# A change to a kernel

A Trainium2 kernel in raw Bass. Each change is traced through the code before it is run; then its result is given, and at the end why.

## The inputs

The reference program's inputs, by name, type and shape:

~~~text
L0_attn_x: float32 [8, 512, 128]
L0_attn_Wq: float32 [128, 128]
L0_attn_bq: float32 [128]
L0_attn_Wk: float32 [128, 8]
L0_attn_bk: float32 [8]
L0_attn_Wv: float32 [128, 8]
L0_attn_bv: float32 [8]
L0_attn_Wo: float32 [128, 128]
L0_attn_bo: float32 [128]
L0_ffn_Wqkv: float32 [6, 128, 3072]
L0_ffn_q_scale: float32 [6, 64]
L0_ffn_k_scale: float32 [6, 64]
L0_ffn_Wo: float32 [6, 1024, 128]
L0_ffn_ln_g: float32 [6, 128]
L0_ffn_ln_b: float32 [6, 128]
L0_ffn_W1: float32 [6, 128, 682]
L0_ffn_b1: float32 [6, 682]
L0_ffn_W2: float32 [6, 341, 128]
L0_ffn_b2: float32 [6, 128]
~~~

## The kernel

This version passes the check below. Parts that the changes do not touch are left out, as marked.

~~~python
from contextlib import ExitStack
import numpy as np
import concourse.bass as bass
from concourse.bass import OrderedEngineSet
from concourse import mybir
from concourse.alu_op_type import AluOpType as ALU
ACT = mybir.ActivationFunctionType
AX = mybir.AxisListType
F32 = mybir.dt.float32
F32R = mybir.dt.float32r
BF16 = mybir.dt.bfloat16
I32 = mybir.dt.int32
P = 128
B, S, D = 8, 512, 128
TILES = S // P
MQA_H, MQA_D = 16, 8
DEPTH, H, DH = 6, 16, 64
INNER = H * DH
WINDOW = 32
FF = int(D * 4 * 2 / 3)
FC = -(-FF // P)
FR = FF - (FC - 1) * P
BIAS_ROW = 96
QK_SCALE = 8.0
MASKED = -1e30
LOWEST = -3e38
LN_EPS = 1e-5
L2_EPS2 = 1e-24
class Events:
    def __init__(self, semaphore, per, ahead=1):
        self.sem, self.per, self.credit = semaphore, per, per * ahead
    def at(self, k, cycle):
        return cycle * self.per + (self.credit + k)
# ... lines 34 to 42 left out
    both = lambda a, b: np.concatenate([a, b], -1)
# ... lines 44 to 46 left out
AHEAD = 6
SLOTS = 32
GROUPS = MQA_H * SLOTS // P
PER_GROUP = MQA_H // GROUPS
HEADS = B * MQA_H
QKV_W = D + 2 * MQA_D
SCORE_SCALE = float(np.float32(1.0) / np.sqrt(np.float32(MQA_D)))
FILLS = 3
QUERIES_AT = (8, 11, 12, 15)
SUM_STATISTICS_AT = (6, 8, 9, 10)
PROB_AT = {0: 0, 1: 512, 3: 896, 2: 1024}
PROB_BANKS = ((0,), (1, 3), (2,))
PROBS_W = 1280
NO_SCORES = HEADS - AHEAD
FIRST_STEP, LAST_STEP = -MQA_H, HEADS + 2 * MQA_H + 6
PIECES = ("q0", "q1", "k0", "k1", "v0", "v1")
HIGH_AT = (129, 130, 137, 138, 141, 142)
LAST_BUT_TWO = B - 3
LOW_AT = {HEADS + 12: (0, 1), HEADS + MQA_H + 12: (2,), HEADS + 2 * MQA_H: (3, 4)}
IN_TAIL = sum(len(pieces) for pieces in LOW_AT.values())
TURN_AT = (2, 6, 10, 14)
def at_least(eng, semaphore, n):
    if n > 0:
        eng.wait_ge(semaphore, n)
def steps():
    for n in range(FIRST_STEP, LAST_STEP):
        yield n, n // MQA_H, n % MQA_H
def batch_of(b):
    return 0 <= b < B
def fills(m):
    if not 0 <= m < HEADS:
        return ()
    return (3, FILLS * m), (2, FILLS * m + 1), (1, FILLS * m + 2)
def columns_of_piece(i):
    return slice(i * (INNER // 2), (i + 1) * (INNER // 2))
def mqa_stage(nc, c, semaphore, weights, x_in, credits, ready, kept, of_layer, tables_in, residual):
    with ExitStack() as ctx:
        def sb(name, shape, dt=F32):
            return ctx.enter_context(nc.sbuf_tensor(name, shape, dt))
        def bank(name):
            return ctx.enter_context(nc.psum_tensor(name, [P, 512], F32))
        def sem(name):
            return semaphore("a_" + name)
        x_tok, xT = c["x_tok"], c["xT"]
        ident, ident_bf, ones = c["ident"], c["ident_bf"], c["ones"]
        mask_qk, masked = sb("a_mask_qk", [P, S]), sb("a_masked", [P, FILLS * S])
        wqkv = sb("a_wqkv", [P, QKV_W])
        wo = sb("a_wo", [P, D])
        bias_in, bias_hi = sb("a_bias_in", [2, QKV_W + D]), sb("a_bias_hi", [2, QKV_W + D], F32R)
        bias, ones_r, minus_row = sb("a_bias", [P, QKV_W + D], F32R), sb("a_ones_r", [P, P], F32R), sb("a_minus_row", [2, 1])
        stat6, stat = sb("a_stat6", [P, 3, TILES, 6]), sb("a_stat", [P, 3, B, TILES, 2])
        var, rstd = sb("a_varb", [P, 3, B, TILES]), sb("a_rstdb", [P, 3, B, TILES])
        xn, xnT = sb("a_xnb", [P, TILES, D]), sb("a_xnTb", [P, S])
        qa = [sb(f"a_qa{p}", [P, TILES, MQA_H, SLOTS], F32R) for p in range(2)]
        ka = sb("a_ka", [P, TILES, PER_GROUP, SLOTS], F32R)
        va = [sb(f"a_va{p}", [P, TILES, SLOTS]) for p in range(2)]
        qT0 = sb("a_qT0", [P, GROUPS, S], F32R)
# ... lines 104 to 109 left out
        recip = sb("a_recipb", [P, GROUPS, TILES, PER_GROUP])
        attn, attnT = sb("a_attnb", [P, TILES, D]), sb("a_attnTb", [P, S])
        o, y = sb("a_ob", [P, TILES, D]), sb("a_yb", [P, TILES, D])
        score = [bank("a_score0"), bank("a_score1")]
        scoreT = [bank("a_scoreT0"), bank("a_scoreT1"), bank("a_scoreT2")]
        near, out_bank, values = bank("a_near"), bank("a_out_bank"), bank("a_values")
        pvT = values[:, :].rearrange("p (t h s) -> p t h s", t=TILES, h=PER_GROUP)
        tables = sb("a_tables", [P, 4, TILES, DH])
# ... lines 118 to 121 left out
        w_loaded, wo_loaded, stored, spread = sem("w_loaded"), sem("wo_loaded"), sem("stored"), sem("spread")
        no_rows, bias_done, zeroed, selected, padded, v_ones = sem("no_rows"), sem("bias"), sem("zeroed"), sem("selected"), sem("padded"), sem("v_ones")
        stats_done = [sem(f"stats{k}") for k in range(3)]
        var_done = [sem(f"var{k}") for k in range(3)]
# ... lines 126 to 136 left out
        oT_full, oT_done, proj_full, proj_done = sem("oT_full"), sem("oT"), sem("proj_full"), sem("proj")
        o_done, x2_done, y_done, yT_full, yT_done = sem("o"), sem("x2"), sem("y"), sem("yT_full"), sem("yT")
        block = ctx.enter_context(nc.Block())
        @block.sync
        def _(sp):
            def load_x(b):
                sp.dma_start(x_tok[:, b * TILES:(b + 1) * TILES, :],
                             x_in[b].rearrange("(t p) d -> p t d", p=P)).then_inc(x_loaded[min(b, 1)], 16)
# ... lines 145 to 153 left out
            for b in range(1, B):
                load_x(b)
            sp.dma_start(wo[:, :], weights["Wo"]).then_inc(wo_loaded, 16)
            for e in credits:
                sp.sem_inc(e.sem, e.credit)
# ... lines 159 to 171 left out
            def load_scales(layer):
                at_least(sp, turned_by, 4 * (DEPTH - 1 - layer))
                sp.dma_start(qs[:, :], of_layer["q_scale"][layer:layer + 1].broadcast_to([P, DH])).then_inc(tables_loaded, 16)
                sp.dma_start(ks[:, :], of_layer["k_scale"][layer:layer + 1].broadcast_to([P, DH])).then_inc(tables_loaded, 16)
            def store_turns(layer):
                sp.wait_ge(turned_by, 4 * (DEPTH - layer))
                sp.dma_start(kept["turns"][layer], ready["turns"][:, :, :, :].rearrange("p k t d -> p (k t d)"))\
                    .then_inc(turns_stored, 16)
# ... lines 180 to 192 left out
        def _(pool):
            pool.wait_ge(zeroed, 1)
            step = [0]
            def select(out, pattern, compare, base, fill, channel):
                nc.gpsimd.affine_select(out=out, in_=out, compare_op=compare, fill=fill, base=base,
                                        pattern=pattern, channel_multiplier=channel).then_inc(selected, 1)
                step[0] += 1
# ... lines 200 to 204 left out
            def inverse_deviation(norm, b):
                pool.wait_ge(var_done[norm], b + 1)
                nc.gpsimd.tensor_tensor(rstd[:, norm, b, :], var[:, norm, b, :], c["minus_half"][:, 0:TILES],
                                        ALU.pow).then_inc(rstd_done[norm], 1)
            def normal_tile(norm, b, out, in_, t):
                return nc.gpsimd.tensor_scalar(out, in_, stat[:, norm, b, t, 0:1], rstd[:, norm, b, t:t + 1],
                                               ALU.subtract, ALU.mult)
            def normal_input(b, tiles):
                pool.wait_ge(rstd_done[0], b + 1)
                at_least(pool, xnT_full, b)
                for t in tiles:
                    nc_op = normal_tile(0, b, xn[:, t, :], x_tok[:, b * TILES + t, :], t)
                    if t == TILES - 1:
                        nc_op.then_inc(xn_done, 1)
            def normal_output(b, tiles):
                pool.wait_ge(rstd_done[1], b + 1)
                for t in tiles:
                    last = normal_tile(1, b, o[:, t, :], o[:, t, :], t)
                    if t == TILES - 1:
                        last.then_inc(o_done, 1)
            def add_output(b):
                pool.wait_ge(o_done, b + 1)
                four = x_tok[:, b * TILES:(b + 1) * TILES, :]
                nc.gpsimd.tensor_tensor(four, four, o[:, :, :], ALU.add).then_inc(x2_done, 1)
            def normal_sum(b, tiles):
                pool.wait_ge(rstd_done[2], b + 1)
                at_least(pool, yT_full, b)
                for t in tiles:
                    last = normal_tile(2, b, y[:, t, :], x_tok[:, b * TILES + t, :], t)
                    if t == TILES - 1:
                        last.then_inc(y_done, 1)
            def no_maxima(b):
                at_least(pool, t2_full, GROUPS * (b - 1))
                nc.gpsimd.memset(qa[b % 2][:, :, :, 24:26].bitcast(F32), 0.0).then_inc(no_max, 1)
            def high_again(b, u):
                pool.wait_ge(hi_done, 2 * b + u + 1)
                two = slice(2 * u, 2 * u + 2)
                nc.gpsimd.tensor_copy(qa[b % 2][:, two, :, 16:24], qa[b % 2][:, two, :, 0:8].bitcast(F32))\
                    .then_inc(again_done, 1)
            def spread_keys(b, i):
                pool.wait_ge(k_flat_done, b + 1)
                at_least(pool, st_full, 3 * MQA_H * (b - 1))
                nc.gpsimd.tensor_scalar(kT[b % 2][:, i, :], k_flat[:, :], own_rows[:, i:i + 1], None,
                                        ALU.mult).then_inc(keys_done, 1)
            def causal(n):
                tile = probs[:, (n // PER_GROUP) % 2, n % PER_GROUP, :]
                for k, (at, every) in enumerate(((0, 512), (896, P))):
                    pool.wait_ge(exp_done, 3 * n + k + 2)
                    two = tile[:, at:at + 2 * every].rearrange("p (a q) -> p a q", a=2)[:, :, 0:P]
                    last = nc.gpsimd.affine_select(out=two, in_=two, compare_op=ALU.is_ge, fill=0.0, base=0,
                                                   pattern=[[0, 2], [1, P]], channel_multiplier=-1)
                last.then_inc(causal_done, 1)
            def negated_maxima(group):
                b, g = group // GROUPS, group % GROUPS
                heads = slice(g * PER_GROUP, (g + 1) * PER_GROUP)
                pool.wait_ge(s_max, PER_GROUP * FILLS * (group + 1))
                pool.wait_ge(q_full, group + 1)
                nc.gpsimd.tensor_scalar(qa[b % 2][:, :, heads, 24], row_max[:, :, heads], -1.0, None,
                                        ALU.mult).then_inc(m_hi, 1)
                pool.wait_ge(m_hi, group + 1)
                nc.gpsimd.tensor_tensor(qa[b % 2][:, :, heads, 25], row_max[:, :, heads],
                                        qa[b % 2][:, :, heads, 24].bitcast(F32), ALU.add).then_inc(m_done, 1)
            def rotation_table(layer, n):
                turn = DEPTH - 1 - layer
                if n == 0:
                    at_least(pool, turns_stored, 16 * turn)
                    pool.wait_ge(tables_loaded, 16 * 4 + 32 * (turn + 1))
                scale = qs if n < 2 else ks
                nc.gpsimd.tensor_tensor(ready["turns"][:, n, :, :], tables[:, n, :, :],
                                        scale[:, :].unsqueeze(1).broadcast_to([P, TILES, DH]), ALU.mult).then_inc(turned_by, 1)
            for n, b, h in steps():
                if 0 <= n < HEADS:
# ... lines 277 to 329 left out
        def _(pe):
            user = {}
            def take(bank_, used):
                if bank_ in user:
                    at_least(pe, *user[bank_])
                user[bank_] = used
            def turned(out, sources, full):
                for t, source in enumerate(sources):
                    last = nc.tensor.transpose(out[:, t * P:(t + 1) * P], source, ident[:, :])
                last.then_inc(full, 1)
# ... lines 340 to 355 left out
            def scoresT(n, k):
                b, g, i = n // MQA_H, n % MQA_H // PER_GROUP, n % PER_GROUP
                at_least(pe, exp_done, 3 * (n - 1) + k + 1)
                if k == 0 and i == 0:
                    pe.wait_ge(t2_done, GROUPS * b + g + 1)
                at = 0
                for kt in PROB_BANKS[k]:
                    width = S - kt * P
                    last = nc.tensor.matmul(scoreT[k][:, at:at + width], kT[b % 2][:, i, kt * P:(kt + 1) * P],
                                            qT1[:, g, kt * P:S], start=True, stop=True)
                    at += width
                last.then_inc(st_full, 1)
            def weighted_values(group, tiles):
                if 0 in tiles:
                    pe.wait_ge(causal_done, PER_GROUP * (group + 1))
                    at_least(pe, attn_done, group)
                for kt in tiles:
                    for i in range(PER_GROUP):
                        last = nc.tensor.matmul(values[32 * i:32 * i + 32, kt * P:S], va[group // GROUPS % 2][:, kt, :],
                                                probs[:, group % 2, i, PROB_AT[kt]:PROB_AT[kt] + S - kt * P],
                                                start=(kt == 0), stop=(kt == TILES - 1))
                if TILES - 1 in tiles:
                    last.then_inc(pv_full, 1)
            def turn_values(group):
                pe.wait_ge(pv_done, group + 1)
                turned(values, [pv[:, t * P:(t + 1) * P] for t in range(TILES)], pvT_full)
            def stacked(b, g):
                return [qa[b % 2][:, t, g * PER_GROUP:(g + 1) * PER_GROUP, :].bitcast(F32).rearrange("p r s -> p (r s)")
                        for t in range(TILES)]
            def turn_with_max(group):
                pe.wait_ge(m_done, group + 1)
                take("near", (t2_done, group + 1))
                turned(near, stacked(group // GROUPS, group % GROUPS), t2_full)
            def turn_xn(b):
                pe.wait_ge(xn_done, b + 1)
                take("near", (xnT_done, b + 1))
                turned(near, [xn[:, t, :] for t in range(TILES)], xnT_full)
            def project(b, u):
                pe.wait_ge(xnT_done, b + 1)
                take("near", (lo_done, 2 * b + u + 1))
                if b == 0:
                    pe.wait_ge(w_loaded, 16 * 7)
                    pe.wait_ge(bias_done, 2)
                out = near[:, 0:2 * QKV_W].rearrange("p (t n) -> p t n", t=2)
                nc.tensor.matmul(out, ones_r[:, :], bias[:, 0:QKV_W].unsqueeze(1).broadcast_to([P, 2, QKV_W]),
                                 start=True, stop=False, skip_group_check=True)
                for t in (2 * u, 2 * u + 1):
                    last = nc.tensor.matmul(out[:, t % 2, :], xnT[:, t * P:(t + 1) * P], wqkv[:, :], start=False,
                                            stop=True, skip_group_check=True)
                last.then_inc(qkv_full, 1)
            def turn_keys(b):
                pe.wait_ge(lo_done, 2 * b + 2)
                take("near", (k_flat_done, b + 1))
                turned(near, [ka[:, t, :, :].bitcast(F32).rearrange("p r s -> p (r s)") for t in range(TILES)], k_full)
            def turn_queries(b, g):
                if g == 0:
                    pe.wait_ge(again_done, 2 * b + 2)
                    at_least(pe, no_max, b - 1)
                take("near", (q_done, GROUPS * b + g + 1))
                turned(near, stacked(b, g), q_full)
            def turn_attn(b):
                pe.wait_ge(attn_done, GROUPS * (b + 1))
                take("out", (oT_done, b + 1))
                turned(out_bank, [attn[:, t, :] for t in range(TILES)], oT_full)
            def project_out(b):
                if b == 0:
                    pe.wait_ge(wo_loaded, 16)
                take("out", (proj_done, b + 1))
                nc.tensor.matmul(out_bank[:, :].rearrange("p (t n) -> p t n", t=TILES), ones_r[:, :],
                                 bias[:, QKV_W:QKV_W + D].unsqueeze(1).broadcast_to([P, TILES, D]), start=True,
                                 stop=False, skip_group_check=True)
                for t in range(TILES):
                    last = nc.tensor.matmul(out_bank[:, t * P:(t + 1) * P], attnT[:, t * P:(t + 1) * P], wo[:, :],
                                            start=False, stop=True, skip_group_check=True)
                last.then_inc(proj_full, 1)
            def turn_y(b):
                pe.wait_ge(y_done, b + 1)
                take("out", (yT_done, b + 1))
                turned(out_bank, [y[:, t, :] for t in range(TILES)], yT_full)
            def between(n, b, h):
                group, i = n // PER_GROUP - 1, h % PER_GROUP
                new, old, oldest = b + 1, b - 1, b - 3
                if 0 <= group < B * GROUPS:
                    if i in (1, 2):
                        weighted_values(group, (0, 1) if i == 1 else (2, 3))
                    elif i == 3:
                        turn_values(group)
                if i == 2 and 0 <= group + 2 < B * GROUPS:
                    turn_with_max(group + 2)
                if batch_of(new):
                    if h == 0:
                        turn_xn(new)
                    elif h in (3, 4):
                        project(new, h - 3)
                    elif h == 7:
                        turn_keys(new)
                    elif h in QUERIES_AT:
                        turn_queries(new, QUERIES_AT.index(h))
                if batch_of(old):
                    if h == 8:
                        turn_attn(old)
                    elif h == 12:
                        project_out(old)
                if batch_of(oldest) and h == (4 if n < HEADS or oldest > LAST_BUT_TWO else 2):
                    turn_y(oldest)
            pe.wait_ge(selected, 1)
            for n, b, h in steps():
# ... lines 463 to 465 left out
                for k in range(3):
                    if k == 2:
                        between(n, b, h)
                    if 0 <= n < HEADS:
                        scoresT(n, k)
                    if k < len(ahead):
                        scores(n + AHEAD, *ahead[k])
        @block.scalar
        def _(act):
            def copy(out, in_):
                return nc.scalar.activation(out, in_, ACT.Copy)
            def exps(n, k):
                group, i = n // PER_GROUP, n % PER_GROUP
                at, width = ((0, 512), (512, 512), (1024, 256))[k]
                act.wait_ge(st_full, 3 * n + k + 1)
                if k == 0 and i == 0:
                    at_least(act, pv_full, group - 1)
                nc.scalar.activation(probs[:, group % 2, i, at:at + width], scoreT[k][:, 0:width], ACT.Exp,
                                     scale=SCORE_SCALE).then_inc(exp_done, 1)
            def turned_input(b):
                act.wait_ge(xnT_full, b + 1)
                at_least(act, qkv_full, 2 * b)
                copy(xnT[:, :], near[:, :]).then_inc(xnT_done, 1)
            def hi_parts(b, u):
                act.wait_ge(qkv_full, 2 * b + u + 1)
                if u == 0:
                    at_least(act, t2_full, GROUPS * (b - 1))
                    at_least(act, pv_full, GROUPS * (b - 1))
                    at_least(act, k_full, b)
                qkv = near[:, 0:2 * QKV_W].rearrange("p (t n) -> p t n", t=2)
                two = slice(2 * u, 2 * u + 2)
                q = qkv[:, :, 0:D].rearrange("p t (h d) -> p t h d", d=MQA_D)
                k = qkv[:, :, D:D + MQA_D].unsqueeze(2).broadcast_to([P, 2, PER_GROUP, MQA_D])
                copy(qa[b % 2][:, two, :, 0:8], q)
                copy(ka[:, two, :, 0:8], k)
                copy(ka[:, two, :, 8:16], k)
                copy(va[b % 2][:, two, 0:MQA_D], qkv[:, :, D + MQA_D:QKV_W]).then_inc(hi_done, 1)
            def keys_turned(b):
                act.wait_ge(k_full, b + 1)
                at_least(act, keys_done, PER_GROUP * b)
                copy(k_flat[:, :], near[:, :]).then_inc(k_flat_done, 1)
            def queries_turned(b, g):
                act.wait_ge(q_full, GROUPS * b + g + 1)
                at_least(act, s_full, PER_GROUP * FILLS * (GROUPS * (b - 1) + g + 1))
                copy(qT0[:, g, :], near[:, :]).then_inc(q_done, 1)
            def turned_with_max(group):
                act.wait_ge(t2_full, group + 1)
                at_least(act, st_full, 3 * PER_GROUP * (group - GROUPS + 1))
                copy(qT1[:, group % GROUPS, :], near[:, :]).then_inc(t2_done, 1)
            def values_group(group):
                act.wait_ge(pv_full, group + 1)
                at_least(act, pvT_full, group)
                copy(pv[:, :], values[:, :]).then_inc(pv_done, 1)
            def attn_turned(b):
                act.wait_ge(oT_full, b + 1)
                at_least(act, proj_full, b)
                copy(attnT[:, :], out_bank[:, :]).then_inc(oT_done, 1)
            def output(b):
                act.wait_ge(proj_full, b + 1)
                at_least(act, x2_done, b)
                copy(o[:, :, :].rearrange("p t d -> p (t d)"), out_bank[:, :]).then_inc(proj_done, 1)
            def output_turned(b):
                act.wait_ge(yT_full, b + 1)
                copy(xT[:, b, 1:S + 1], out_bank[:, :]).then_inc(yT_done, 1)
            act.wait_ge(zeroed, 1)
            nc.scalar.activation(c["exp_warm"][:, :], c["minus_half"][:, 0:1], ACT.Exp)
            def between(n, b, h):
                group = n // PER_GROUP - 1
                new, old, oldest = b + 1, b - 1, b - 3
                if h % PER_GROUP == 2:
                    if 0 <= group < B * GROUPS:
                        values_group(group)
                    if 0 <= group + 2 < B * GROUPS:
                        turned_with_max(group + 2)
                if batch_of(new):
                    if h == 0:
                        turned_input(new)
                    elif h in (3, 4):
                        hi_parts(new, h - 3)
                    elif h == 7:
                        keys_turned(new)
                    elif h in QUERIES_AT:
                        queries_turned(new, QUERIES_AT.index(h))
                if batch_of(old):
                    if h == 8:
                        attn_turned(old)
                    elif h == 12:
                        output(old)
                if batch_of(oldest) and h == 4:
                    output_turned(oldest)
            def split_high(i):
                act.wait_ge(weights_loaded, 64)
                copy(ready["hi"][:, columns_of_piece(i)], ready["in"][:, columns_of_piece(i)]).then_inc(split_hi, 1)
# ... lines 559 to 567 left out
        def _(dve):
# ... lines 569 to 576 left out
            nc.vector.memset(minus_row[:, :], -1.0)
            nc.vector.memset(bias[:, :].bitcast(F32), 0.0)
            nc.vector.memset(c["ones"][:, :], 1.0).then_inc(zeroed, 1)
            dve.wait_ge(zeroed, 1)
            nc.vector.memset(minus_row[0:1, :], 0.0).then_inc(no_rows, 1)
            nc.vector.tensor_copy(ones_r[:, :], c["ones"][:, :])
            def other_constants():
                nc.vector.memset(c["mean_of"][:, :], 1.0 / D)
                nc.vector.memset(c["guess_bias"][:, :], GUESS_BIAS)
                nc.vector.memset(c["three"][:, :], 3.0 + GUESS_ERROR)
                nc.vector.memset(c["twelve"][:, :], 12.0)
                nc.vector.memset(c["mask_win"][0:WINDOW, :], 0.0)
                nc.vector.memset(c["mask_first"][0:WINDOW, :], 0.0).then_inc(zeroed, 1)
            def statistics(norm, b, tiles, t):
                last = nc.vector.bn_stats(stat6[:, norm, t, :], tiles[t])
                if t == TILES - 1:
                    last.then_inc(stats_done[norm], 1)
            def variance(norm, b):
                dve.wait_ge(stats_done[norm], 2 * b + 1)
                for t in range(TILES):
                    last = nc.vector.bn_aggr(stat[:, norm, b, t, :], stat6[:, norm, t, :])
                last.then_inc(stats_done[norm], 1)
                dve.wait_ge(stats_done[norm], 2 * b + 2)
                nc.vector.tensor_scalar(var[:, norm, b, :], stat[:, norm, b, :, 1], LN_EPS, None,
                                        ALU.add).then_inc(var_done[norm], 1)
            def split_biases():
                dve.wait_ge(w_loaded, 16 * 7)
                nc.vector.tensor_copy(bias_hi[:, :], bias_in[:, :]).then_inc(bias_done, 1)
                dve.wait_ge(bias_done, 1)
                dve.wait_ge(no_rows, 2)
                nc.vector.scalar_tensor_tensor(out=bias[0:2, :], in0=bias_hi[:, :].bitcast(F32), scalar=minus_row[:, 0:1],
                                               in1=bias_in[:, :], op0=ALU.mult, op1=ALU.add).then_inc(bias_done, 1)
            def tiles_of(b):
                return [x_tok[:, b * TILES + t, :] for t in range(TILES)]
            def input_statistics(b):
                dve.wait_ge(x_loaded[min(b, 1)], 16 * (B - 1) if b else 16)
                for t in range(TILES):
                    statistics(0, b, tiles_of(b), t)
                variance(0, b)
            def output_statistics(b, t):
                dve.wait_ge(proj_done, b + 1)
                statistics(1, b, [o[:, t_, :] for t_ in range(TILES)], t)
            def sum_statistics(b, t):
                dve.wait_ge(x2_done, b + 1)
                statistics(2, b, tiles_of(b), t)
            def normal_tile(norm, b, out, in_, t):
                return nc.vector.tensor_scalar(out, in_, stat[:, norm, b, t, 0:1], rstd[:, norm, b, t:t + 1],
                                               ALU.subtract, ALU.mult)
            def normal_output(b):
                dve.wait_ge(rstd_done[1], b + 1)
                for t in range(TILES):
                    last = normal_tile(1, b, o[:, t, :], o[:, t, :], t)
                last.then_inc(o_done, 1)
            def add_output(b):
                dve.wait_ge(o_done, b + 1)
                four = x_tok[:, b * TILES:(b + 1) * TILES, :]
                nc.vector.tensor_tensor(four, four, o[:, :, :], ALU.add).then_inc(x2_done, 1)
            def normal_sum(b):
                dve.wait_ge(rstd_done[2], b + 1)
                dve.wait_ge(yT_full, b)
                for t in range(TILES):
                    last = normal_tile(2, b, y[:, t, :], x_tok[:, b * TILES + t, :], t)
                last.then_inc(y_done, 1)
            def lo_parts(b, u):
                dve.wait_ge(hi_done, 2 * b + u + 1)
                if u == 0:
                    at_least(dve, t2_full, GROUPS * (b - 1))
                qkv = near[:, 0:2 * QKV_W].rearrange("p (t n) -> p t n", t=2)
                two = slice(2 * u, 2 * u + 2)
                q = qkv[:, :, 0:D].rearrange("p t (h d) -> p t h d", d=MQA_D)
                k = qkv[:, :, D:D + MQA_D].unsqueeze(2).broadcast_to([P, 2, PER_GROUP, MQA_D])
                nc.vector.tensor_tensor(qa[b % 2][:, two, :, 8:16], q, qa[b % 2][:, two, :, 0:8].bitcast(F32), ALU.subtract)
                nc.vector.tensor_tensor(ka[:, two, :, 16:24], k, ka[:, two, :, 0:8].bitcast(F32),
                                        ALU.subtract).then_inc(lo_done, 1)
            def maxima(m, qt, fill):
                h = m % MQA_H
                dve.wait_ge(s_full, fill + 1)
                at_least(dve, s_max, fill - FILLS + 1)
                def largest(qt, at):
                    n = (qt + 1) * P
                    place = slice((fill % FILLS) * S + at, (fill % FILLS) * S + at + n)
                    return nc.vector.tensor_tensor_reduce(
                        out=masked[:, place], in0=score[fill % 2][:, at:at + n], in1=mask_qk[:, 4 * P - n:4 * P], scale=1.0,
                        scalar=LOWEST, op0=ALU.add, op1=ALU.max, accum_out=row_max[:, qt, h:h + 1])
# ... lines 661 to 664 left out
            def weighted(group):
                b, g = group // GROUPS, group % GROUPS
                dve.wait_ge(pvT_full, group + 1)
                nc.vector.reciprocal(recip[:, g, :, :], pvT[:, :, :, MQA_D]).then_inc(recip_done, 1)
                dve.wait_ge(recip_done, group + 1)
                if g == 0:
                    at_least(dve, oT_full, b)
                width = PER_GROUP * MQA_D
                nc.vector.tensor_tensor(
                    attn[:, :, g * width:(g + 1) * width].rearrange("p t (h d) -> p t h d", d=MQA_D),
                    pvT[:, :, :, 0:MQA_D], recip[:, g, :, :].unsqueeze(3).broadcast_to([P, TILES, PER_GROUP, MQA_D]),
                    ALU.mult).then_inc(attn_done, 1)
            def split_low(i):
                cols = columns_of_piece(i)
                dve.wait_ge(split_hi, i + 1)
                nc.vector.tensor_tensor(ready["lo"][:, cols], ready["in"][:, cols], ready["hi"][:, cols].bitcast(F32),
                                        ALU.subtract).then_inc(split_lo, 1)
# ... lines 682 to 723 left out
QKV = 3 * INNER
PAIRS = H // 2
HALF = PAIRS // 2
KEYS = 2 * WINDOW
WINDOWS = P // WINDOW
PART = {"q": 0, "k": 1, "v": 2}
HALVES = S // (2 * P)
PER = TILES // HALVES
HS = PER * P
STEPS = B * HALVES
LEAD = 2
G_COL, B_COL = 2 * FC, 2 * FC + 1
GUESS_SCALE = float(-0.5 * np.log(2.0) / 2 ** 23)
GUESS_BIAS = float(0.5 * np.log(2.0) * (127 - 0.043))
GUESS_ERROR = 3.33e-4
ROOT_SCALE = 16.0
LAST_COPIED = (("q_T", "k_T"), ("q_T", "k_T"))
LAG = 2
RAW = QKV + 2 * FC * P
PARTS = (B - 1 - LAG) * HALVES
PART_W = RAW // PARTS
assert PARTS * PART_W == RAW
CYCLE = {
# ... lines 747 to 755 left out
NEXT_WEIGHTS = {
# ... lines 757 to 762 left out
UNITS = [(b, 0, TILES) for b in range(B - 1)] + [(B - 1, h * PER, PER) for h in range(HALVES)]
LAST = {
# ... lines 765 to 776 left out
OUTPUT = ("Y", "YS", "YR", "YN", "YA")
FFN = ("XF", "mean", "XC", "FSQ", "var", "FV", "FP", "spread", "XM", "XH", "XL", "Xl", "GG", "GEL", "AA", "AM", "F4", "XN")
RELEASE = {"Tq": ("q_T", 1), "Tk": ("k_T", 1), "X": ("pT", 1), "V": ("oT", 1), "W": ("x_mid", 1),
           "mean": ("centred", 1), "var": ("xn", 1), "GG": ("gelu", FC), "AA": ("gated", FC),
           "F4": ("x_new", 1)}
RINGS = ("Tq", "Tk", "X", "V", "W", "mean", "var", "GG", "AA", "F4")
def tokens(engine):
    for token in CYCLE[engine].split():
        name, _, t = token.partition(":")
        yield token, name, int(t) if t else 0
def slots():
    found, at = {}, 0
    for token, name, t in tokens("PE"):
        if name in RINGS:
            found[token] = at % 2
            at += 1
    assert at % 2 == 0
    return found
SLOT = slots()
def in_cycle(name, t):
    return next(at for _, n, at in tokens("PE") if n == name and (at - t) % PER == 0)
def steps_of(engine, at=None, begin=0, end=None):
# ... lines 799 to 812 left out
        if at is None and (engine, token) in (("Act", "EO:-2"), ("DVE", "XN")):
# ... lines 814 to 822 left out
def last_steps(engine):
    at = STEPS - 1
    for token in LAST[engine].split():
        name, _, n = token.partition(":")
        if name in OUTPUT:
            yield at, (name,), int(n), ""
            continue
        same = [(t, x) for x, kind, t in tokens(engine) if kind == name and (name in FFN or (int(n) - t) % PER == 0)]
        t, steady = same[0]
        at = int(n) + LAG if name in FFN else (int(n) - t) // PER
        yield at, (name,), t, steady
# ... lines 834 to 847 left out
def ready_weights(sb):
    return {"in": sb("in_qkv", [P, RAW]), "hi": sb("qkv_hi", [P, QKV], F32R), "lo": sb("qkv_lo", [P, QKV], F32R),
            "turns": sb("turns", [P, 4, TILES, DH])}
def layers_stage(nc, c, e, w, prepared, kept, residual, out_dram):
    with ExitStack() as ctx:
        def sb(name, shape, dt=F32):
            return ctx.enter_context(nc.sbuf_tensor(name, shape, dt))
        def banks(name):
            return ctx.enter_context(nc.psum_tensor(name, [P, 2 * 512], F32))
        def sem(name):
            return ctx.enter_context(nc.semaphore(name))
# ... lines 859 to 862 left out
        wo = sb("wo", [P, INNER // P, D])
# ... lines 864 to 880 left out
        weights, attnT = sb("weightsb", [P, PAIRS, 2, KEYS]), sb("attnT", [P, PAIRS, HS])
# ... lines 882 to 897 left out
        turned, stats, var_done, rstd_done = sem("o_turned"), sem("o_stats"), sem("o_vard"), sem("o_rstdd")
        normalised, summed, stored, x_loaded = sem("o_normalised"), sem("o_summed"), sem("o_stored"), sem("o_x_loaded")
        AT_ONCE = QKV // S
        block = ctx.enter_context(nc.Block())
        ident, ident_bf, ones = c["ident"], c["ident_bf"], c["ones"]
        xT = c["xT"]
        def wait_tile(eng, name, t, when, k=1):
            base, p = when
            eng.wait_ge(e[name].sem, e[name].at((t + PER * p) * (e[name].per // PER) + k, base))
        def wait_halves(eng, name, t, when):
            wait_tile(eng, name, t, when, 2)
        def heads_half(kind):
            half = "ab".index(kind[0])
            return half, slice(half * INNER // 2, (half + 1) * INNER // 2)
        def wait_half(eng, name, when, k=1):
            base, p = when
            eng.wait_ge(e[name].sem, e[name].at((p - LAG) * e[name].per + k, base))
        def wait_pair(eng, name, t, when, k=1):
            base, p = when
            eng.wait_ge(e[name].sem, e[name].at((p + t // PER) * e[name].per + k, base))
        def residual_of(u):
            b, first, n = UNITS[u]
            if b < AT_ONCE:
                return in_qkv[:, b * S + first * P:b * S + (first + n) * P]
            at = (b - AT_ONCE) * S + first * P
            return in_lo[:, at:at + n * P]
        def turned_of(u):
            return proj[:, u % 2 * 512:u % 2 * 512 + UNITS[u][2] * P]
        def normal_of(u):
            return squares[:, u % 2 * S:u % 2 * S + UNITS[u][2] * P]
        def wait_moved(eng, t, when):
            base, p = when
            moved = e[f"v_moved{t % PER}"]
            eng.wait_ge(moved.sem, moved.at((p + t // PER) * 160 + 160, base))
        def where(b, p, t):
            off, tile = divmod(PER * p + t, TILES)
            return (off % B if b is None else b + off), tile
        def columns(b, p, t, rows, begin, end):
            seq, tile = where(b, p, t)
            return xT[rows, bass.ds(seq, 1), 1 + tile * P + begin:1 + tile * P + end].rearrange("p a n -> p (a n)")
        def first_tile(b, p, t):
            return b is None and PER * p + t == 0
        low, high, every = slice(0, P // 2), slice(P // 2, P), slice(0, P)
        def run(eng, name, step, new_layer=lambda layer: None, last_layer=lambda: None):
            def cycle(when, b, layer, *place):
                for s_, t, token, ahead in steps_of(name, *place):
                    step(s_, t, token, when, b, layer + ahead if ahead else layer)
            def middle(layer, prepare=True):
                with eng.Fori(LAG, B - 1) as b:
                    base = eng.snap(layer * STEPS + b * HALVES)
                    part = eng.snap(layer * PARTS + b * HALVES) if prepare and name in ("Act", "DVE") else None
                    for p in range(HALVES):
                        for s_, t, token, ahead in steps_of(name):
                            if s_[0] in ("HP", "LP"):
                                if prepare:
                                    step(s_, p, part, (base, p), b, layer)
                            else:
                                step(s_, t, token, (base, p), b, layer)
# ... lines 956 to 981 left out
        def columns_of(x):
            at = PART[x[0]] * INNER + int(x[1]) * (INNER // 2)
            return slice(at, at + INNER // 2)
        def high_done(new):
            return new * 2 + 1
        def low_done(new):
            return new * 2 + 2
        def of_heads(x):
            return x.rearrange("p (h a d) -> p h a d", a=2, d=DH // 2)
        @block.sync
        def _(sp):
# ... lines 993 to 1066 left out
            def last_layer():
                for x in PIECES:
                    sp.wait_ge(p_qkv[x], low_done(DEPTH - 1))
                sp.sem_inc(sp_ready, 1)
                sp.dma_start(in_qkv[:, 0:QKV].rearrange("p (n d) -> p n d", d=D), residual[:, 0:AT_ONCE * TILES, :])\
                    .then_inc(x_loaded, 16)
                sp.dma_start(in_lo[:, 0:(B - AT_ONCE) * S].rearrange("p (n d) -> p n d", d=D),
                             residual[:, AT_ONCE * TILES:B * TILES, :]).then_inc(x_loaded, 16)
# ... lines 1075 to 1081 left out
            for u, (b, first, n) in enumerate(UNITS):
                sp.wait_ge(summed, u + 1)
                sp.dma_start(out_dram[b].rearrange("(t p) d -> p t d", p=P)[:, first:first + n, :],
                             residual_of(u).rearrange("p (t d) -> p t d", d=D)).then_inc(stored, 16)
            sp.wait_ge(stored, 16 * len(UNITS))
            sp.wait_ge(raw_loaded, (DEPTH - 1) * 64)
            sp.wait_ge(p_ffn, DEPTH * 176)
            sp.wait_ge(wo_loaded, DEPTH * 32)
        @block.gpsimd
        def _(pool):
            def clear():
                nc.gpsimd.memset(kT[:, :, HS - WINDOW:HS], 0.0)
                nc.gpsimd.memset(sums[:, :, :, :, 1], L2_EPS2)
                nc.gpsimd.memset(w2[:, FC - 1, :], 0.0)
                nc.gpsimd.memset(in_w1[:, :, FF:FC * P], 0.0)
                nc.gpsimd.memset(col[:, :], 0.0)
                nc.gpsimd.memset(hidden[:, FC - 1, :], 0.0).then_inc(padded, 1)
                pool.wait_ge(padded, 1)
                nc.gpsimd.memset(hidden[BIAS_ROW:BIAS_ROW + 1, FC - 1, :], 1.0).then_inc(padded, 1)
                pool.wait_ge(padded, 2)
                nc.gpsimd.memset(v[P - WINDOW:P, TILES - 1, :, :, :], 0.0).then_inc(padded, 1)
                pool.wait_ge(padded, 3)
# ... lines 1104 to 1116 left out
            def step(s_, t, token, when, b, new):
# ... lines 1118 to 1131 left out
                elif kind == "PN":
# ... lines 1133 to 1135 left out
                    nc.gpsimd.tensor_tensor(heads(weights), heads(probs), recip[:, t % 2, :].unsqueeze(2)
                                            .broadcast_to([P, H, KEYS]), ALU.mult).then_inc(e["weights"].sem, 1)
                elif kind == "XSd":
                    if b is None and (PER * p + t) % (PER * STEPS) == 0:
# ... lines 1140 to 1174 left out
        def _(pe):
            user = {}
            def release(name, t):
                event, k = RELEASE[name]
                if name in FFN:
                    return event, k - LAG * e[event].per
                if e[event].per == 1:
                    return event, t // PER + k
                return event, t * (e[event].per // PER) + k
            def take(token, name, t, when):
                slot = SLOT[token]
                if slot in user:
                    event, k = user[slot]
                    pe.wait_ge(e[event].sem, e[event].at(k, when[0]))
                user[slot] = release(name, t)
                return ring[slot]
            def next_cycle(cycles=1):
                for slot, (event, k) in user.items():
                    user[slot] = (event, k - cycles * e[event].per)
            def step(s_, t, token, when):
# ... lines 1195 to 1269 left out
                elif kind == "Y":
# ... lines 1271 to 1277 left out
                    for i in range(n):
                        at = 1 + (first + i) * P
                        last = nc.tensor.transpose(turned_of(t)[:, i * P:(i + 1) * P], c["xT"][:, b, at:at + P], ident[:, :])
                    last.then_inc(turned, 1)
                else:
                    ffn(kind, token, t, when)
            def ffn(kind, token, t, when):
                if kind == "mean":
                    out = take(token, kind, t, when)
                    wait_half(pe, "xf", when)
                    nc.tensor.matmul(out[:, 0:HS], c["mean_of"][:, :], xf[:, 0:HS], start=True,
                                     stop=True).then_inc(e["mean_full"].sem, 1)
                elif kind == "var":
                    out = take(token, kind, t, when)
# ... lines 1292 to 1321 left out
            def cycle(base, *place):
                for s_, t, token, _ in steps_of("PE", *place):
                    step(s_, t, token, (base, 0))
                next_cycle()
# ... lines 1326 to 1343 left out
            for at, s_, t, token in last_steps("PE"):
# ... lines 1345 to 1348 left out
        def _(act):
            def copy(out, in_):
                return nc.scalar.activation(out, in_, ACT.Copy)
            def step(s_, t, token, when, b, new):
# ... lines 1353 to 1378 left out
                elif kind == "IG":
# ... lines 1380 to 1382 left out
                    nc.scalar.activation(norms[:, t % 2, :], floors[:, t % 2, :].bitcast(I32), ACT.Exp, scale=GUESS_SCALE,
                                         bias=c["guess_bias"][:, 0:1]).then_inc(e["guess"].sem, 1)
                elif kind == "EQ":
                    wait_tile(act, "s_full", t - 2, when)
# ... lines 1387 to 1395 left out
                elif kind == "MK":
                    mask = c["mask_first" if where(b, p, t)[1] == 0 else "mask_win"]
                    wait_tile(act, "shifted", t - 1, when)
                    copy(score[:, :].rearrange("p (a k) -> p a k", a=2),
                         mask[:, :].unsqueeze(1).broadcast_to([P, 2, 512])).then_inc(e["masked"].sem, 1)
                elif kind == "EXP":
                    wait_tile(act, "shifted", t, when)
# ... lines 1403 to 1448 left out
                elif kind == "GEL":
                    wait_half(act, "gate_full", when)
                    for k in range(FC):
                        n = P if k < FC - 1 else FR
                        nc.scalar.activation(hidden[0:n, k, :], ring[SLOT["GG"]][0:n, k * HS:(k + 1) * HS], ACT.Gelu,
                                             bias=col[0:n, FC + k:FC + k + 1]).then_inc(e["gelu"].sem, 1)
                    nc.scalar.activation(exp_table[:, :], c["minus_half"][:, 0:1], ACT.Exp)
            run(act, "Act", step)
        @block.vector
        def _(dve):
            def step(s_, t, token, when, b, new):
# ... lines 1460 to 1473 left out
                    def table(n):
                        return turns[:, 2 * j + n, tile, :].rearrange("p (a d) -> p a d", a=2).unsqueeze(1)\
                            .broadcast_to([P, H // 2, 2, DH // 2])
# ... lines 1477 to 1532 left out
                elif kind == "YS":
                    n = UNITS[t][2]
                    dve.wait_ge(turned, t + 1)
                    for i in range(n):
                        last = nc.vector.bn_stats(stat6[:, t % 2, i, :], turned_of(t)[:, i * P:(i + 1) * P])
# ... lines 1538 to 1588 left out
def program(nc, a, out_dram):
    with ExitStack() as ctx:
        def sb(name, shape, dt=F32):
            return ctx.enter_context(nc.sbuf_tensor(name, shape, dt))
        def sem(name):
            return ctx.enter_context(nc.semaphore(name))
        c = {
            "xT": sb("xT", [P, B, S + 1]),
# ... lines 1597 to 1605 left out
        dram = lambda name, *shape: nc.dram_tensor(name, shape, F32, kind="Internal").ap()
        kept = {"turns": dram("turns_kept", DEPTH, P, 4 * TILES * DH)}
        residual = nc.dram_tensor("residual", (P, B * TILES, D), F32, kind="Internal").ap()
        with nc.sbuf_tensor("x_tok", [P, B * TILES, D], F32) as x_tok:
# ... lines 1610 to 1613 left out
FFN_INPUTS = ("Wqkv", "q_scale", "k_scale", "Wo", "ln_g", "ln_b", "W1", "b1", "W2", "b2")
def kernel(**inputs):
    import concourse.bacc as bacc
    from concourse.bass_utils import run_bass_kernel_spmd
    nc = bacc.Bacc("TRN2", target_bir_lowering=False, num_devices=1)
    arrays = {name: np.ascontiguousarray(a) for name, a in inputs.items()}
    arrays["tables"] = rotary_tables()
    args = {n: nc.dram_tensor(n, a.shape, mybir.dt.from_np(a.dtype), kind="ExternalInput").ap()
            for n, a in arrays.items()}
    out = nc.dram_tensor("out", (B, S, D), F32, kind="ExternalOutput").ap()
    program(nc, args, out)
    return run_bass_kernel_spmd(nc, [arrays], core_ids=[0]).results[0]["out"]
~~~

## The check

Each version is built for the chip and then run in the instruction-level simulator with its race detector on. The run must end, and the outputs must be finite and agree with the reference within bounds. A version can fail by a data race, a semaphore race, a deadlock, NaN or inf, wrong values, a read of memory that it has not written, or a refusal by the build. The simulator fills memory that was never written with NaN and refuses most reads of bytes that still belong to an earlier tile.

## Change 1, to the kernel above

~~~diff
--- before.py
+++ after.py
@@ -420,18 +420,24 @@
             def project_out(b):
                 if b == 0:
                     pe.wait_ge(wo_loaded, 16)
-                take("out", (proj_done, b + 1))
+                take("out", (proj_done, b + 2 if b == B - 1 else b + 1))
                 nc.tensor.matmul(out_bank[:, :].rearrange("p (t n) -> p t n", t=TILES), ones_r[:, :],
                                  bias[:, QKV_W:QKV_W + D].unsqueeze(1).broadcast_to([P, TILES, D]), start=True,
                                  stop=False, skip_group_check=True)
                 for t in range(TILES):
                     last = nc.tensor.matmul(out_bank[:, t * P:(t + 1) * P], attnT[:, t * P:(t + 1) * P], wo[:, :],
                                             start=False, stop=True, skip_group_check=True)
-                last.then_inc(proj_full, 1)
+                    if t == TILES - 1 or (t == 1 and b == B - 1):
+                        last.then_inc(proj_full, 1)
             def turn_y(b):
                 pe.wait_ge(y_done, b + 1)
                 take("out", (yT_done, b + 1))
-                turned(out_bank, [y[:, t, :] for t in range(TILES)], yT_full)
+                if b < B - 1:
+                    turned(out_bank, [y[:, t, :] for t in range(TILES)], yT_full)
+                else:
+                    turned(out_bank[:, 0:S // 2], [y[:, t, :] for t in (0, 1)], yT_full)
+                    pe.wait_ge(y_done, b + 2)
+                    turned(out_bank[:, S // 2:S], [y[:, t, :] for t in (2, 3)], yT_full)
             def between(n, b, h):
                 group, i = n // PER_GROUP - 1, h % PER_GROUP
                 new, old, oldest = b + 1, b - 1, b - 3
@@ -523,10 +529,20 @@
             def output(b):
                 act.wait_ge(proj_full, b + 1)
                 at_least(act, x2_done, b)
-                copy(o[:, :, :].rearrange("p t d -> p (t d)"), out_bank[:, :]).then_inc(proj_done, 1)
+                if b < B - 1:
+                    copy(o[:, :, :].rearrange("p t d -> p (t d)"), out_bank[:, :]).then_inc(proj_done, 1)
+                else:
+                    copy(o[:, 0:2, :].rearrange("p t d -> p (t d)"), out_bank[:, 0:S // 2]).then_inc(proj_done, 1)
+                    act.wait_ge(proj_full, b + 2)
+                    copy(o[:, 2:4, :].rearrange("p t d -> p (t d)"), out_bank[:, S // 2:S]).then_inc(proj_done, 1)
             def output_turned(b):
                 act.wait_ge(yT_full, b + 1)
-                copy(xT[:, b, 1:S + 1], out_bank[:, :]).then_inc(yT_done, 1)
+                if b < B - 1:
+                    copy(xT[:, b, 1:S + 1], out_bank[:, :]).then_inc(yT_done, 1)
+                else:
+                    copy(xT[:, b, 1:S // 2 + 1], out_bank[:, 0:S // 2])
+                    act.wait_ge(yT_full, b + 2)
+                    copy(xT[:, b, S // 2 + 1:S + 1], out_bank[:, S // 2:S]).then_inc(yT_done, 1)
             act.wait_ge(zeroed, 1)
             nc.scalar.activation(c["exp_warm"][:, :], c["minus_half"][:, 0:1], ACT.Exp)
             def between(n, b, h):
@@ -614,7 +630,7 @@
                     statistics(0, b, tiles_of(b), t)
                 variance(0, b)
             def output_statistics(b, t):
-                dve.wait_ge(proj_done, b + 1)
+                dve.wait_ge(proj_done, b + 2 if b == B - 1 and t >= 2 else b + 1)
                 statistics(1, b, [o[:, t_, :] for t_ in range(TILES)], t)
             def sum_statistics(b, t):
                 dve.wait_ge(x2_done, b + 1)
@@ -636,7 +652,8 @@
                 dve.wait_ge(yT_full, b)
                 for t in range(TILES):
                     last = normal_tile(2, b, y[:, t, :], x_tok[:, b * TILES + t, :], t)
-                last.then_inc(y_done, 1)
+                    if t == TILES - 1 or (t == 1 and b == B - 1):
+                        last.then_inc(y_done, 1)
             def lo_parts(b, u):
                 dve.wait_ge(hi_done, 2 * b + u + 1)
                 if u == 0:
~~~

### Trace

1. The hunks, in order.
   - `project_out` (PE): the release recorded for "out" becomes `proj_done` at b + 2 for b = 7. `proj_full` gets an extra increment after t = 1 of the last batch. PSUM: `out_bank`.
   - `turn_y` (PE): for b = 7 the transposes go into `out_bank[:, 0:256]` and `out_bank[:, 256:512]`, with a wait on `y_done` between and two increments of `yT_full`.
   - `output` (ACT): for b = 7 there are two copies from `out_bank` to `o`, with a wait on `proj_full` between and two increments of `proj_done`.
   - `output_turned` (ACT): for b = 7 there are two copies from `out_bank` to `xT`, with a wait on `yT_full` between and one increment of `yT_done`.
   - `output_statistics` (DVE): tiles 2 and 3 of b = 7 wait for `proj_done` at b + 2.
   - `normal_sum` (DVE): `y_done` is incremented after t = 1 and t = 3 when b = 7.

2. Counts of `proj_full` and `proj_done`. Batches 0 to 6 add one each, so both stand at 7 before the last batch. In `project_out(7)`, `proj_full` becomes 8 after t = 1 and 9 after t = 3. `output(7)` waits for `proj_full` 8, copies and raises `proj_done` to 8, then waits for 9 and raises `proj_done` to 9. A middle batch, b = 3, waits for `proj_full` 4 and raises `proj_done` to 4, as before. Statistics of b = 7 wait for 8 (t = 0, 1) and 9 (t = 2, 3). These counts close.

3. Counts of `y_done` and `yT_full`. Before b = 7 both are 7. The DVE's `normal_sum(7)` makes `y_done` 8 after tile 1 and 9 after tile 3. `turn_y(7)` waits for 8, then 9. Its two calls of `turned` make `yT_full` 8 and 9, which `output_turned(7)` awaits in that order. `yT_done` ends at 8, as before.

4. Could Pool, whose `normal_sum(b, tiles)` was not changed, serve b = 7? Its increment fires only at `t == TILES - 1`, so `y_done` 9 would never come. The calls of both functions are in lines left out. The DVE's form takes all four tiles and is one of the pieces for the tail, and the new test `b == B - 1` stands in it. Nothing printed puts batch 7 on Pool, so this stays open without a finding.

5. Order of users of "out" on PE. In block b = 8 with h = 2, `turn_y(5)` runs, since oldest = 5 is not above `LAST_BUT_TWO` = 5 and n is not below `HEADS`. At h = 8 comes `turn_attn(7)`, at h = 12 `project_out(7)`. Then `turn_y(6)` runs at b = 9, h = 4 and `turn_y(7)` at b = 10, h = 4. `turn_y(6)` therefore waits through `take` for `proj_done` 9, which is met after the second copy. `turn_y(7)` waits for `yT_done` 7. ACT runs `output(7)` and then `output_turned(6)`, the same order, so no cycle arises here.

6. SBUF halves. While the DVE reads `o[:, 0, :]` after `proj_done` 8, ACT may write `o[:, 2:4, :]`; these bytes are disjoint. While PE reads `y[:, 0]` and `y[:, 1]`, the DVE writes `y[:, 2]` and `y[:, 3]`, also disjoint. The `xT` columns 1 to 256 and 257 to 512 together cover the old `1:S + 1`. The first `xT` copy has no increment, but ACT is a strict FIFO and the second copy carries `yT_done`.

7. Data already present in the first half. The bias matmul of `project_out` has `start=True` over all 512 columns. Matmuls t = 0 and t = 1 add to columns 0 to 255, and no later matmul clears bits. So the first half holds its final sums at `proj_full` 8, and the values are right if the read is undisturbed.

8. Is the read of the first half undisturbed? `bank(name)` makes `out_bank` a `[P, 512]` F32 tensor: 2048 bytes per partition, exactly one bank. After t = 1, PE goes on without any wait:
   `last = nc.tensor.matmul(out_bank[:, t * P:(t + 1) * P], ...)` for t = 2 and t = 3, writing columns 256 to 511 on all 128 partitions.
   At the same time `act.wait_ge(proj_full, b + 1)` passes at 8, and ACT runs `copy(o[:, 0:2, :]..., out_bank[:, 0:S // 2])`. Nothing orders the two: PE does not wait on `proj_done` 8 before t = 2, and ACT waits for `proj_full` 9 only after the first copy.
   The Trainium skill's page on PSUM states that two engines on the same bank and quadrant at once raise `PSUM_COLLISION`, also at disjoint columns, and that the hardware does not arbitrate. All four quadrants are shared here. The split by columns gives no protection.

9. Could some other wait hold ACT back until t = 3 has finished? `output(7)` also has `at_least(act, x2_done, 7)`, which concerns batch 6 and says nothing of PE's matmuls. If it is met late the accesses may miss each other in time, but no edge orders them.

10. The same question for `turn_y(7)`. After `yT_full` 8, ACT copies `out_bank[:, 0:256]` to `xT`. PE waits for `pe.wait_ge(y_done, b + 2)`, an event of the DVE, and then transposes into `out_bank[:, 256:512]`. No wait on `yT_done` or any other ACT event stands between. The second half may be written during ACT's first read, so this is a second unordered pair in the same bank.

11. Comparison with the code before. `output` waited for the single `proj_full` after t = 3, and the next PE writer waited for `proj_done` through `take`. That gave the bank to one engine at a time. The added increment at t = 1 breaks this discipline. In `project` the two halves of `near` are separated by `lo_done`, through `take("near", (lo_done, ...))`; `project_out(7)` has no such wait.

12. Weighing. Semaphore counts close, SBUF regions are disjoint and the sums are complete. The faults are the PE writes of the second half of `out_bank` unordered with ACT's read of the first half, in `project_out(7)` first and again in `turn_y(7)`. The first is met earlier, with matmuls t = 2 and 3 issued directly behind the increment. The Pool question of step 4 ranks below, as it rests on unprinted calls. The forecast is a PSUM bank conflict reported as a data race.

Verdict before the run: it fails with a data race (chance of passing: 12 in 100).

### Result

The version failed with a data race.

~~~text
PsumBankConflict: PSUM bank conflict (core 0): Activation READ(a_out_bank) and the earlier PE WRITE(a_out_bank) both use PSUM bank 6, partitions 0-31, and nothing orders them: the earlier instruction is PE instruction #2128 and engine Activation is only synchronized with PE instructions through #2126.
Prior Instruction I-4659 :  PE Matmult out=[dt.float32@a_out_bank_set+384:[[512, 128], [1, 128]]] in=[dt.float32@a_wo_set:[[128, 128], [1, 128]], dt.float32@a_attnTb_set+384:[[512, 128], [1, 128]]] start_tensor_calc=False stop_tensor_calc=True tile_size=(128, 128) tile_position=(0, 0)  update:S[a_proj_full]++1
Current Instruction I-5964 : ACT Activation wait:S[a_x2]>=7 out=[dt.float32@a_ob_set:[[512, 128], [1, 256]]] in=[dt.float32@a_out_bank_set:[[512, 128], [1, 256]], 0, 1, 0] func=ActivationFunctionType.Copy  update:S[a_proj]++1
~~~

## Trying a fix

Step 8 found it, and step 10 its twin in `turn_y(7)`. `a_out_bank_set+384` is the t = 3 matmul, PE #2128; the Activation read of columns 0 to 255 is synchronized only through #2126, t = 1. Second halves need another bank: `near`, idle since `turn_with_max(31)`.

~~~diff
--- before.py
+++ after.py
@@ -422,9 +422,13 @@
                     pe.wait_ge(wo_loaded, 16)
                 take("out", (proj_done, b + 2 if b == B - 1 else b + 1))
-                nc.tensor.matmul(out_bank[:, :].rearrange("p (t n) -> p t n", t=TILES), ones_r[:, :],
-                                 bias[:, QKV_W:QKV_W + D].unsqueeze(1).broadcast_to([P, TILES, D]), start=True,
-                                 stop=False, skip_group_check=True)
+                if b == B - 1:
+                    take("near", (proj_done, b + 2))
+                for bank_ in ((out_bank, near) if b == B - 1 else (out_bank,)):
+                    nc.tensor.matmul(bank_[:, :].rearrange("p (t n) -> p t n", t=TILES), ones_r[:, :],
+                                     bias[:, QKV_W:QKV_W + D].unsqueeze(1).broadcast_to([P, TILES, D]), start=True,
+                                     stop=False, skip_group_check=True)
                 for t in range(TILES):
-                    last = nc.tensor.matmul(out_bank[:, t * P:(t + 1) * P], attnT[:, t * P:(t + 1) * P], wo[:, :],
+                    bank_ = near if b == B - 1 and t >= 2 else out_bank
+                    last = nc.tensor.matmul(bank_[:, t * P:(t + 1) * P], attnT[:, t * P:(t + 1) * P], wo[:, :],
                                             start=False, stop=True, skip_group_check=True)
                     if t == TILES - 1 or (t == 1 and b == B - 1):
@@ -438,5 +442,6 @@
                     turned(out_bank[:, 0:S // 2], [y[:, t, :] for t in (0, 1)], yT_full)
                     pe.wait_ge(y_done, b + 2)
-                    turned(out_bank[:, S // 2:S], [y[:, t, :] for t in (2, 3)], yT_full)
+                    take("near", (yT_done, b + 1))
+                    turned(near[:, S // 2:S], [y[:, t, :] for t in (2, 3)], yT_full)
             def between(n, b, h):
                 group, i = n // PER_GROUP - 1, h % PER_GROUP
@@ -535,5 +540,5 @@
                     copy(o[:, 0:2, :].rearrange("p t d -> p (t d)"), out_bank[:, 0:S // 2]).then_inc(proj_done, 1)
                     act.wait_ge(proj_full, b + 2)
-                    copy(o[:, 2:4, :].rearrange("p t d -> p (t d)"), out_bank[:, S // 2:S]).then_inc(proj_done, 1)
+                    copy(o[:, 2:4, :].rearrange("p t d -> p (t d)"), near[:, S // 2:S]).then_inc(proj_done, 1)
             def output_turned(b):
                 act.wait_ge(yT_full, b + 1)
@@ -543,5 +548,5 @@
                     copy(xT[:, b, 1:S // 2 + 1], out_bank[:, 0:S // 2])
                     act.wait_ge(yT_full, b + 2)
-                    copy(xT[:, b, S // 2 + 1:S + 1], out_bank[:, S // 2:S]).then_inc(yT_done, 1)
+                    copy(xT[:, b, S // 2 + 1:S + 1], near[:, S // 2:S]).then_inc(yT_done, 1)
             act.wait_ge(zeroed, 1)
             nc.scalar.activation(c["exp_warm"][:, :], c["minus_half"][:, 0:1], ACT.Exp)
~~~

ACT reads first halves from `out_bank` while PE writes second halves to `near`, so both pairs use different banks. `take` orders `near` after `t2_done` 32, then `proj_done` 9. Each bank gets its own bias matmul, and no count or allocation changes. The remaining risks are an unprinted tail use of `near` or a count in unprinted lines, such as which engine serves `normal_sum` for batch 7; both look unlikely. Chance of passing: 85 in 100.

The patched version passed the check.

The pass confirms that second halves in `near` remove both unordered pairs from the check; the part in `project_out(7)` and the part in `turn_y(7)` were not run apart, and the patched version was not run on a chip. Another bank is not the only cure: a wait of PE for ACT's first copy before the second half is written would order each pair too, at the price of that overlap. The patch cures the fault and keeps the split. One order is now wider than needed: "out" still records `proj_done` b + 2, so `turn_y(6)` also waits for the copy from `near`; b + 1 would do. That `near` is idle rests partly on left-out lines.

## Why change 1 failed

The rule that decides the case is the one on the Trainium skill's PSUM page: two different engines must not be on one bank and quadrant together, whatever columns they use. Before the change the single `proj_full` increment after t = 3, and the next writer's wait through `take`, gave the whole bank to one engine at a time.

On a chip an actual overlap gives `PSUM_COLLISION`, status 1004 and mostly wrong data for the reader, per the PSUM page; whether the two overlap in time here is not run.

The trace in hindsight. The forecast was right. Steps 8 and 9 decided it, and they hold: no PE wait after t = 1, and a wait on `x2_done` that concerns only batch 6. Recomputing the counts in steps 2, 3 and 5 gives the same values: `proj_full` 8 and 9, `y_done` 8 and 9, `turn_y(5)` at h = 2.

Step 4 rested on left-out calls; the patched version keeps `pe.wait_ge(y_done, b + 2)` and its run ends, so the count 9 is reached. Step 10's second pair was not reported; the patched version does not have it, since the later transposes go to `near`. Step 11 is wrong to speak of two halves of `near`: both calls of `project` for a batch write the same columns, `near[:, 0:2 * QKV_W]`, for different tiles, and `lo_done` orders that reuse.

To carry over. When a completion signal is moved forward so that a reader starts on half of a PSUM tensor, check whether the other half, still to be written, lies in the same bank and 32-partition quadrant with no wait between the two accesses; disjoint columns do not separate two engines.
